# A change to a kernel

A Trainium2 kernel in raw Bass. Each change is traced through the code before it is run; then its result is given, and at the end why.

## The inputs

From the reference program:

~~~python
kernel_name = 'mk_flamingo_gated_d4_seqx_r8_309f21'
~~~

The reference program's inputs, by name, type and shape:

~~~text
x: float32 [2, 512, 128]
ctx_1024: float32 [2, 77, 128]
mask_Bx1xSxS2_if1: int32 [2, 1, 512, 77]
g_xattn: float32 [4]
g_ffn: float32 [4]
L0_xattn_w_sim: float32 [384]
L0_xattn_b_sim: float32 [1]
L0_xattn_W_qv: float32 [512, 128]
L0_xattn_b_qv: float32 [128]
L0_ffn_w1_shared: float32 [128, 512]
L0_ffn_w2_shared: float32 [512, 128]
L0_ffn_w1_routed: float32 [8, 128, 512]
L0_ffn_w2_routed: float32 [8, 512, 128]
L0_ffn_w_router: float32 [128, 8]
L1_xattn_Wq: float32 [128, 1024]
L1_xattn_Wk: float32 [128, 1024]
L1_xattn_Wv: float32 [128, 1024]
L1_xattn_Wo: float32 [1024, 128]
L1_ffn_w1: float32 [512, 128]
L1_ffn_b1: float32 [512]
L1_ffn_w2: float32 [128, 512]
L1_ffn_b2: float32 [128]
L2_xattn_Wq: float32 [128, 128]
L2_xattn_Wk: float32 [128, 128]
L2_xattn_Wv: float32 [128, 128]
L2_xattn_Wo: float32 [128, 128]
L2_xattn_bo: float32 [128]
L2_ffn_w_gate: float32 [512, 128]
L2_ffn_w_up: float32 [512, 128]
L2_ffn_w_down: float32 [128, 512]
L3_xattn_Wq: float32 [128, 128]
L3_xattn_bq: float32 [128]
L3_xattn_Wk: float32 [128, 128]
L3_xattn_bk: float32 [128]
L3_xattn_Wv: float32 [128, 128]
L3_xattn_bv: float32 [128]
L3_ffn_Wr: float32 [128, 8]
L3_ffn_br: float32 [8]
L3_ffn_W1: float32 [8, 128, 512]
L3_ffn_b1: float32 [8, 512]
L3_ffn_W2: float32 [8, 512, 128]
L3_ffn_b2: float32 [8, 128]
~~~

## The kernel

This version passes the check below. Parts that the changes do not touch are left out, as marked.

~~~python
from contextlib import ExitStack
import numpy as np
import concourse.bass as bass
from concourse import mybir
ALU = mybir.AluOpType
ACT = mybir.ActivationFunctionType
F32 = mybir.dt.float32
BF16 = mybir.dt.bfloat16
F32R = mybir.dt.float32r
I32 = mybir.dt.int32
U32 = mybir.dt.uint32
AX = mybir.AxisListType.X
RMAX = bass.bass_isa.ReduceOp.max
RADD = bass.bass_isa.ReduceOp.add
P = 128
B, SEQ, D = 2, 512, 128
TB = SEQ // P
T = B * TB
R = 77
E = 8
FF = 512
C = FF // P
H = 16
HR = H * R
CH = -(-HR // P)
HB = 512 // R
# ... lines 27 to 32 stand in the diff
MAGIC = 1.5 * 2.0 ** 23
# ... lines 34 to 37 left out
class Ring:
# ... lines 39 to 42 left out
    def bank(self, key):
        return self.banks[self.use[key][0]]
    def full(self, key):
        return self.full_sems[self.use[key][0]]
    def free(self, key):
        return self.free_sems[self.use[key][0]]
# ... lines 49 to 52 left out
    def filled(self, key):
        return self.full(key), self.use[key][1] + 1
    def freed(self, key):
        return self.free(key), self.use[key][1] + 1
def bank_keys():
    s = ["cb0"]
    o = []
# ... lines 60 to 81 stand in the diff
            if layer == "L2x" and n < B:
                s.append(("q2", n))
# ... lines 84 to 108 left out
def program(nc, a, out):
    ctx = ExitStack()
    with ctx:
        def sb(name, shape, dt=F32):
            return ctx.enter_context(nc.sbuf_tensor(name, shape, dt))
        def sem(name):
            return ctx.enter_context(nc.semaphore(name))
# ... lines 116 to 125 left out
        w_router = sb("w_router", [P, E])
        experts = sb("experts", [P, E + 1, 2, FF])
        wqT1 = sb("wqT1", [P, H * DH1 // P, D])
# ... lines 129 to 141 left out
        b1_3 = sb("b1_3", [P, E, C])
        ident = sb("ident", [P, P])
# ... lines 144 to 149 stand in the diff
        G = sb("G", [P, 8])
        m0 = sb("m0", [P, B, R])
        cb0 = sb("cb0_row", [1, B * R])
        m1 = sb("m1", [P, B, HR])
        n1 = sb("n1", [P, B, CH, D])
        kv2T = sb("kv2T", [P, 2, B * R])
        k2blk = sb("k2blk", [P, B, H, R])
        v2 = sb("v2", [P, B, CH, D])
# ... lines 158 to 173 left out
        ln = sb("ln", [P, T, D])
        lnT = sb("lnT", [P, T, P])
        lnTf = lnT[:, :, :].rearrange("p t n -> p (t n)")
        att_all = sb("att_all", [P, B * TB * (R + P)])
        att = att_all[:, 0:B * TB * R].rearrange("p (b t r) -> p b t r", b=B, t=TB)
        attT = att_all[0:R, B * TB * R:].rearrange("r (b n) -> r b n", b=B)
        amax = sb("amax", [P, B, TB])
        asum = sb("asum", [P, B, TB])
        hq_prod = sb("hq_prod", [P, 2, B, TB * P])
# ... lines 183 to 195 stand in the diff
        psums = sb("psums", [P, 4, 2, H])
# ... lines 197 to 203 left out
        sc3 = sb("sc3", [1, B, 8])
# ... lines 205 to 213 stand in the diff
            "p (w c r) -> p w c r", w=2, c=NK1)
        silu = pr[:, :, 0:FF]
# ... lines 216 to 224 left out
        w2s = acc[:, :, :, :].rearrange("p b t d -> p b (t d)")
# ... lines 226 to 231 stand in the diff
               hq_prod[:, :, :, :].rearrange("p w b n -> p (w b n)")[:, 0:HR]]
        b2_flat = m1[:, :, :].rearrange("p b n -> p (b n)")[0:1, 0:E * D]
# ... lines 234 to 239 left out
                        [sem(f"{name}{i}_free") for i in range(len(part))], keys)
# ... lines 241 to 248 stand in the diff
        const_ready = sem("const_ready")
        pool_step = sem("pool_step")
        dve_step = sem("dve_step")
# ... lines 252 to 260 stand in the diff
        wq_ready = sem("wq_ready")
# ... lines 262 to 271 left out
        gap_ready = sem("gap_ready")
        gap_exp = sem("gap_exp")
# ... lines 274 to 289 left out
        def ln_done(layer, b):
            return ln_ready, 2 * LAYERS.index(layer) + b + 1
        def lnT_done(layer, b):
            return TR.freed(("lnT", layer, b))
# ... lines 294 to 300 left out
        def _(sp):
            def ld(name, dst, src):
                sp.dma_start(dst, src).then_inc(ld_sem[name], 16)
# ... lines 304 to 318 left out
            ld("l2x", w2x[:, :, :], a["w2x"])
            ld("l2x", bo2[:, :], a["bo2"].partition_broadcast(P))
# ... lines 321 to 329 stand in the diff
            ld("l1f", b2_1[:, :], a["b2_1"].partition_broadcast(P))
            ld("l2f", fw_gu[:, :, :], a["fw_gu"])
            ld("l2f", fw_d[:, :, :], a["fw_d"])
# ... lines 333 to 339 stand in the diff
            ld("l3f", b2_flat, a["b2_3"])
            outr = out.rearrange("b (t p) d -> p (b t) d", p=P)
            for b in range(B):
                sp.wait_ge(x_final, b + 1)
                sp.dma_start(outr[:, b * TB:b * TB + TB, :], x[:, b * TB:b * TB + TB, :]).then_inc(stored, 16)
            sp.wait_ge(stored, 16 * B)
        @block.gpsimd
        def _(pool):
            pool.dma_start(gates[:, 0:4], a["g_xattn"].partition_broadcast(P)).then_inc(ld_sem["gates"], 16)
            pool.dma_start(gates[:, 4:8], a["g_ffn"].partition_broadcast(P)).then_inc(ld_sem["gates"], 16)
            pool.memset(ident[:, :], 0.0).then_inc(pool_step, 1)
            pool.memset(headmask[:, :], 1.0).then_inc(pool_step, 1)
            pool.memset(ones[:, :], 1.0)
            pool.memset(inv_seq[:, :], 1.0 / SEQ)
# ... lines 354 to 359 stand in the diff
            pool.affine_select(out=headmask[:, :], in_=headmask[:, :], compare_op=ALU.is_ge, fill=0.0,
                               base=0, pattern=[[-DH2, H]], channel_multiplier=1).then_inc(pool_step, 1)
            pool.wait_ge(pool_step, 3)
            pool.affine_select(out=headmask[:, :], in_=headmask[:, :], compare_op=ALU.is_ge, fill=0.0,
# ... lines 364 to 369 stand in the diff
            def add_bias(layer, bias, gate):
# ... lines 371 to 375 left out
                for b in range(B):
                    rows = x[:, b * TB:b * TB + TB, :]
# ... lines 378 to 380 left out
            def weight_totals():
                pool.wait_ge(wstat_ready, 1)
                pool.partition_all_reduce(wall[:, 0:2], wstat[:, 0:2], P, RMAX)
                pool.partition_all_reduce(wall[:, 2:5], wstat[:, 2:5], P, RADD).then_inc(wall_ready, 1)
            def normalise(layer):
                for n in range(T):
                    pool.wait_ge(p_recip, T * (layer == "L2x") + n + 1)
                    v = pr4[n % 4].rearrange("p (h r) -> p h r", h=H)
                    pool.tensor_tensor(v, v, psums[:, n % 4, 1, :].unsqueeze(2).to_broadcast([P, H, R]),
# ... lines 390 to 409 stand in the diff
                pool.partition_all_reduce(hall[:, i:i + 1], hmax[:, B * C + i:B * C + i + 1], P,
                                          RMAX).then_inc(amax_all, 1)
            pool.wait_ge(*loaded("l2x"))
# ... lines 413 to 415 left out
        def _(act):
            def copy_out(ring_, key, dst, src):
                act.wait_ge(*ring_.filled(key))
                act.activation(dst, src, ACT.Copy).then_inc(ring_.free(key), 1)
            def copy_chunks(key, dst, c0, c1):
                bank = TR.bank(key)
                act.wait_ge(*TR.filled(key))
                full = min(c1, HR // P)
                ins = act.activation(dst[:, c0:full, :],
                                     bank[:, 0:(full - c0) * P].rearrange("p (c k) -> p c k", k=P), ACT.Copy)
                if full < c1:
                    ins = act.activation(dst[0:HR - full * P, full, :],
                                         bank[0:HR - full * P, (full - c0) * P:(full - c0 + 1) * P], ACT.Copy)
                ins.then_inc(TR.free(key), 1)
            def transposed(layer, b):
                copy_out(TR, ("lnT", layer, b), lnTf[:, b * SEQ:b * SEQ + SEQ], TR.bank(("lnT", layer, b))[:, :])
# ... lines 432 to 436 left out
            def keys_values_1(w):
                for i in range(3):
                    n = min(3, NK1 - 3 * i)
                    copy_out(S, ("kv1", w, i), kv1T[:, w, 3 * i:3 * i + n, :],
                             S.bank(("kv1", w, i))[:, 0:n * B * R].rearrange("p (c r) -> p c r", c=n))
# ... lines 442 to 444 left out
            for b in range(B):
                act.wait_ge(*S.freed(("sim", b)))
                act.activation(att[:, b, :, :], att[:, b, :, :], ACT.Exp).then_inc(att_exp, 1)
# ... lines 448 to 463 stand in the diff
            act.wait_ge(*S.filled("k3"))
            act.activation(k3T[:, :], S.bank("k3")[:, 0:B * R], ACT.Identity, bias=b3x[:, 1:2]).then_inc(S.free("k3"), 1)
            for b in range(B):
                for i, (c0, c1) in enumerate(TCH):
                    copy_chunks(("n1", b, i), n1[:, b, :, :], c0, c1)
                if b == 0:
                    act.wait_ge(*S.filled("m3"))
# ... lines 471 to 496 stand in the diff
                    act.wait_ge(*S.freed((layer, n, len(HEADS) - 1)))
                    act.activation(pr4[n % 4], pr4[n % 4], ACT.Exp, scale=scale).then_inc(p_exp, 1)
# ... lines 499 to 565 left out
        def _(pe):
            def acquire(ring_, key):
                if ring_.reused(key):
                    pe.wait_ge(*ring_.freed_before(key))
                return ring_.bank(key)
            def transpose_rows(layer, b):
                key = ("lnT", layer, b)
                bank = acquire(TR, key)
                pe.wait_ge(*ln_done(layer, b))
                for t in range(TB):
                    ins = pe.transpose(bank[:, t * P:t * P + P], ln[:, b * TB + t, :], ident[:, :])
                ins.then_inc(TR.full(key), 1)
# ... lines 578 to 584 left out
            def transpose_chunks(key, src, c0, c1, id_):
                bank = acquire(TR, key)
                for c in range(c0, c1):
                    n = min(P, HR - c * P)
                    ins = pe.transpose(bank[0:n, (c - c0) * P:(c - c0 + 1) * P], src[:, c * P:c * P + n], id_[:, :])
                ins.then_inc(TR.full(key), 1)
# ... lines 591 to 597 stand in the diff
                    for c in range(3 * i, min(3 * i + 3, NK1)):
                        ins = pe.matmul(bank[:, (c - 3 * i) * B * R:(c - 3 * i + 1) * B * R],
                                        wkv1[:, w, c * P:c * P + P], ctxTf, start=True, stop=True)
                    ins.then_inc(S.full(("kv1", w, i)), 1)
# ... lines 602 to 607 left out
            for b in range(B):
                bank = acquire(S, ("sim", b))
                pe.wait_ge(*lnT_done("L0x", b))
                for t in range(TB):
                    o = bank[:, t * R:t * R + R]
# ... lines 613 to 620 stand in the diff
                    bank = acquire(S, key)
                    pe.wait_ge(*S.freed(("kv1", w, 2)))
                    for h in range(h0, h1):
                        p0, c = DH1 * (h // NK1), h % NK1
# ... lines 625 to 631 stand in the diff
                pe.matmul(bank[:, 0:1], ones[:, :], bat[:, b, 2:3], start=True, stop=True)
# ... lines 633 to 658 left out
            def m3_and_v3():
                bank = acquire(S, "m3")
                pe.wait_ge(*S.freed("k3"))
# ... lines 662 to 664 left out
                for b in range(B):
# ... lines 666 to 671 stand in the diff
            pe.matmul(bank[:, 0:B * R], w2x[:, 1, :], ctxTf, start=True, stop=True)
            pe.matmul(bank[:, B * R:2 * B * R], w2x[:, 2, :], ctxTf, start=True, stop=True).then_inc(S.full("kv2"), 1)
            pe.wait_ge(*loaded("l3x"))
            bank = acquire(S, "k3")
            pe.matmul(bank[:, 0:B * R], w3x[:, 1, :], ctxTf, start=True, stop=True).then_inc(S.full("k3"), 1)
            pe.wait_ge(*S.freed(("n1T", len(HALVES) - 1)))
            for b in range(B):
                for i, (c0, c1) in enumerate(TCH):
# ... lines 680 to 726 stand in the diff
# ... lines 727 to 895 left out
        def _(dve):
            steps = [0]
            def step(ins):
                steps[0] += 1
                ins.then_inc(dve_step, 1)
                dve.wait_ge(dve_step, steps[0])
# ... lines 902 to 933 left out
            dve.tensor_scalar(cb0[:, :], S.bank("cb0")[0:1, 0:B * R], b_sim[:, 0:1], None, ALU.add).then_inc(S.free("cb0"), 1)
            dve.wait_ge(*S.freed("cb0"))
            dve.wait_ge(*loaded("x1"))
            normalise("L0x", 1)
            dve.wait_ge(*loaded("mask"))
# ... lines 939 to 945 stand in the diff
                        return kv2T[:, w, b * R:b * R + R].unsqueeze(1).to_broadcast([P, H, R])
                    dve.tensor_tensor(k2blk[:, b, :, :], blocks(0), m, ALU.mult)
                    dve.tensor_tensor(v2T[b].rearrange("p (h r) -> p h r", h=H), blocks(1), m,
                                      ALU.mult).then_inc(v2T_ready, 1)
# ... lines 950 to 981 left out
            for b in range(B):
# ... lines 983 to 1019 stand in the diff
                for i, (w, op) in enumerate(((fw1[:, :], ALU.max), (flat(fw2), ALU.max), (fw_gu[:, 0, :], ALU.add),
                                             (fw_gu[:, 1, :], ALU.add), (flat(fw_d), ALU.add))):
                    ins = dve.tensor_reduce(wstat[:, i:i + 1], w, AX, op, apply_absolute_value=True)
                ins.then_inc(wstat_ready, 1)
            def weight_quantise():
# ... lines 1025 to 1038 left out
                for w, q in ((fw1[:, :], fw1q[:, :]), (flat(fw2), flat(fw2q)), (fw_gu[:, 0, :], guq[:, 0, :]),
# ... lines 1040 to 1070 stand in the diff
                    if n >= 4:
                        dve.wait_ge(*TR.filled(("pT", layer, n - 4, len(TCH) - 1)))
                    for i, (h0, h1) in enumerate(HEADS):
                        key = (layer, n, i)
                        v = S.bank(key)[:, 0:(h1 - h0) * R].rearrange("p (h r) -> p h r", h=h1 - h0)
                        dve.wait_ge(*S.filled(key))
# ... lines 1077 to 1084 stand in the diff
                        less_max(n + 1)
                    dve.wait_ge(p_exp, base + n + 1)
# ... lines 1087 to 1209 left out
            for b in range(B):
                rows, key = x[:, b * TB:b * TB + TB, :], ("L3f", b)
                dve.wait_ge(*O.filled(key))
                dve.scalar_tensor_tensor(rows, O.bank(key)[:, :].rearrange("p (t d) -> p t d", t=TB), G[:, 7:8],
                                         rows, ALU.mult, ALU.add).then_inc(x_final, 1)
def layout(i):
    def rows(w, n):
# ... lines 1217 to 1232 stand in the diff
        "b2_1": f["L1_ffn_b2"],
# ... lines 1234 to 1255 left out
~~~

## The check

Each version is built for the chip and then run in the instruction-level simulator with its race detector on. The run must end, and the outputs must be finite and agree with the reference within bounds. A version can fail by a data race, a semaphore race, a deadlock, NaN or inf, wrong values, a read of memory that it has not written, or a refusal by the build. The simulator fills memory that was never written with NaN and refuses most reads of bytes that still belong to an earlier tile.

## Change 1, to the kernel above

~~~diff
--- before.py
+++ after.py
@@ -27,6 +27,10 @@
 HEADS = [(h, min(h + HB, H)) for h in range(0, H, HB)]
 DH1, DH2 = 64, D // H
 NK1 = H * DH1 // P
+K2 = 2
+NB = (SEQ * B * K2 + E * (P - 1)) // P
+NW = E
+GRP = [(g, min(g + 4, NB)) for g in range(0, NB, 4)]
 HALVES = [(h, min(h + 3, half + H // 2)) for half in (0, H // 2) for h in range(half, half + H // 2, 3)]
 TCH = [(c, min(c + 4, CH)) for c in range(0, CH, 4)]
 EPS = 1e-5
@@ -60,22 +64,28 @@
     t = [("lnT", "L0x", b) for b in range(B)]
     s += [("kv1", 0, i) for i in range(3)]
     s += [("sim", b) for b in range(B)]
-    s += [("kv1", 1, i) for i in range(3)]
-    s += [("m1", i) for i in range(len(HALVES))]
     s += [("hc", b) for b in range(B)]
     t += [("aT0", b) for b in range(B)]
     s += [("hq", b) for b in range(B)]
     o += [("L0x", b) for b in range(B)]
+    t += [("lnT", "L0f", b) for b in range(B)]
+    s += [("router", b) for b in range(B)]
+    s += [("kv1", 1, i) for i in range(3)]
+    s += ["rank"]
+    s += [("m1", i) for i in range(len(HALVES))]
     s += [("n1T", i) for i in range(len(HALVES))]
     s += ["kv2", "k3", "m3", "v3"]
     t += [("n1", b, i) for b in range(B) for i in range(len(TCH))]
-    t += [("lnT", "L0f", b) for b in range(B)]
-    s += [("router", b) for b in range(B)]
+    s += [("sh", 0, c) for c in range(C)]
     t += [("v2", b, i) for b in range(B) for i in range(len(TCH))]
-    for b in range(B):
-        for e in range(E + 1):
-            s += [("h0", b, e, c) for c in range(C)]
-            o.append(("y0", b, e))
+    o += [("shy", 0)]
+    for g, (j0, j1) in enumerate(GRP):
+        t.append(("xgT", g))
+    for j in range(NB):
+        s.append(("bu", j))
+        o.append(("dn", j))
+    s += [("sh", 1, c) for c in range(C)]
+    o += [("shy", 1)]
     for layer in ("L1x", "L2x"):
         t += [("lnT", layer, b) for b in range(B)]
         for n in range(T):
@@ -144,6 +154,9 @@
         identb = sb("identb", [P, P], BF16)
         ones = sb("ones", [P, P])
         iota8 = sb("iota8", [P, E])
+        iotaj = sb("iotaj", [P, NB])
+        before = sb("before", [P, P], BF16)
+        onesb = sb("onesb", [P, P], BF16)
         headmask = sb("headmask", [P, H])
         inv_seq = sb("inv_seq", [P, 1])
         magic = sb("magic", [P, 1])
@@ -183,13 +196,21 @@
         hqT, prodT = hq_prod[:, 0, :, :], hq_prod[:, 1, :, :]
         bat = sb("bat", [P, B, 12])
         wb0 = sb("wb0", [P, B, D])
-        logits = sb("logits", [P, B, TB, E])
-        top = sb("top", [P, B, TB, 8])
-        topi = sb("topi", [P, B, TB, 8], U32)
-        topf = sb("topf", [P, B, TB, 8])
-        tw = sb("tw", [P, B, 4, TB])
-        cw = sb("cw", [P, B, TB, E])
-        cw2 = sb("cw2", [P, B, TB, E])
+        logits = sb("logits", [P, T, E])
+        top = sb("top", [P, T, 8])
+        topi = sb("topi", [P, T, 8], U32)
+        topf = sb("topf", [P, T, 8])
+        tw = sb("tw", [P, 3, T])
+        pw = sb("pw", [P, K2, T])
+        oh = sb("oh", [P, K2, T, E])
+        taken = sb("taken", [P, T, E], BF16)
+        nblk = sb("nblk", [P, 4, E])
+        slot = sb("slot", [P, T, E])
+        slots = sb("slots", [P, K2, T, E])
+        posf = sb("posf", [P, K2, T])
+        pos = sb("pos", [P, K2, T], U32)
+        eidf = sb("eidf", [P, NB])
+        eid = sb("eid", [P, NB], U32)
         hT = sb("hT", [P, 2, C, TB * P])
         acc = sb("acc", [P, B, TB, D])
         pmax = sb("pmax", [P, 4, H])
@@ -205,9 +226,6 @@
         top3 = sb("top3", [1, B, 8])
         top3i = sb("top3i", [1, B, 8], U32)
         b1s = sb("b1s", [P, B, C])
-        with ExitStack() as split:
-            w1S = split.enter_context(nc.sbuf_tensor("w1S", [P, 2, 2, FF], F32R))
-            lnS = split.enter_context(nc.sbuf_tensor("lnS", [P, 2, T * P], F32R))
         pr = sb("pr", [P, 3, HR])
         prT = sb("prT", [P, 2, CH, P])
         kv1T = hT[:, :, :, :].rearrange("p n c k -> p (n c k)")[:, 0:2 * NK1 * B * R].rearrange(
@@ -226,6 +244,14 @@
         ctxTf = ctxT[:, :, :].rearrange("p b r -> p (b r)")
         ex_flat = experts[:, :, :, :].rearrange("p e w n -> p (e w n)")
         b1_flat = b1_3[:, :, :].rearrange("p e c -> p (e c)")
+        xs = pr[:, :, :].rearrange("p n c -> p (n c)")[:, 0:NB * D].rearrange("p (j d) -> p j d", j=NB)
+        prTf = prT[:, :, :, :].rearrange("p n c k -> p (n c k)")
+        xgT = prTf[:, 0:2 * 4 * P].rearrange("p (g n) -> p g n", g=2)
+        hb = prTf[:, 2 * 4 * P:2 * 4 * P + 3 * C * P].rearrange("p (n c k) -> p n c k", n=3, c=C)
+        gy = ex_flat[:, 0:K2 * T * D].rearrange("p (k t d) -> p k t d", k=K2, t=T)
+        ysb = acc[:, 0, :, :]
+        zero = acc[:, 1, 0, :]
+        past = acc[:, 1, 1:3, :].rearrange("p a d -> p (a d)")[:, 0:NB * E].rearrange("p (j e) -> p j e", j=NB)
         nT = pr[:, 1:1 + B, :]
         pr4 = [pr[:, 0, :], pr[:, 1, :], pr[:, 2, :], att_all[:, 0:HR]]
         v2T = [wkv1[:, :, :].rearrange("p w n -> p (w n)")[:, 0:HR],
@@ -241,8 +267,10 @@
         S = ring("S", banks[0:4], s_keys)
         TR = ring("T", banks[4:6], t_keys)
         O = ring("O", banks[6:8], o_keys)
+        xg = nc.dram_tensor("xg", (NB * P, D), F32, kind="Internal").ap()
+        yg = nc.dram_tensor("yg", (NB * P, D), F32, kind="Internal").ap()
         DMAS = {"x0": 1, "x1": 1, "ctx": 4, "gates": 2, "l0x": 3, "wk1": 1, "l1x": 3, "l2x": 2, "l3x": 3, "mask": 1,
-                "l1f": 4, "l2f": 2, "l3f": 6, **{f"expert{k}": 2 for k in range(E + 1)}}
+                "l1f": 4, "l2f": 2, "l3f": 6, "shared": 2}
         ld_sem = {n: sem("loaded_" + n) for n in DMAS}
         def loaded(name):
             return ld_sem[name], 16 * DMAS[name]
@@ -252,9 +280,18 @@
         gates_ready = sem("gates_ready")
         m0_ready = sem("m0_ready")
         v2T_ready = sem("v2T_ready")
-        lnS_ready = sem("lnS_ready")
-        w1S_ready = sem("w1S_ready")
-        w1S_high = sem("w1S_high")
+        zero_ready = sem("zero_ready")
+        xg_zero = sem("xg_zero")
+        taken_ready = sem("taken_ready")
+        pos_ready = sem("pos_ready")
+        eid_ready = sem("eid_ready")
+        scattered = sem("scattered")
+        xs_loaded = [sem(f"xs{g}_loaded") for g in range(len(GRP))]
+        w_loaded = [sem(f"w{i}_loaded") for i in range(NW)]
+        ysb_full = sem("ysb_full")
+        y_stored = [sem(f"y{i}_stored") for i in range(4)]
+        gathered = [sem(f"gathered{t}") for t in range(T)]
+        combined = sem("combined")
         pen_ready = sem("pen_ready")
         wstat_ready = sem("wstat_ready")
         wall_ready = sem("wall_ready")
@@ -321,9 +358,11 @@
             ld("l3x", w3x[:, :, :], a["w3x"])
             ld("l3x", b3x[:, :], a["b3x"])
             ld("l3x", row_bv3[:, :], a["bv3"])
-            for k in range(E + 1):
-                ld(f"expert{k}", experts[:, k, 0, :], a["w1_0"][:, k, :])
-                ld(f"expert{k}", experts[:, k, 1, :], a["w2_0"][:, k, :])
+            ld("shared", experts[:, E, 0, :], a["w1_s"])
+            ld("shared", experts[:, E, 1, :], a["w2_s"])
+            sp.wait_ge(zero_ready, 1)
+            sp.dma_start(xg.rearrange("(j p) d -> p j d", p=P),
+                         zero.unsqueeze(1).to_broadcast([P, NB, D])).then_inc(xg_zero, 16)
             ld("l1f", fw1[:, :], a["fw1"])
             ld("l1f", fw2[:, :, :], a["fw2"])
             ld("l1f", fb1[:, :], a["fb1"])
@@ -333,7 +372,26 @@
             ld("l3f", wr3[:, :], a["wr3"])
             ld("l3f", br3[:, :], a["br3"])
             ld("l3f", b1_3[:, :, :], a["b1_3"])
-            sp.wait_ge(*O.filled(("y0", B - 1, E)))
+            def weights(j):
+                if j >= NW:
+                    sp.wait_ge(*O.filled(("dn", j - NW)))
+                e = sp.value_load(eid[0:1, j:j + 1], min_val=0, max_val=E - 1)
+                sp.dma_start(experts[:, j % NW, :, :].rearrange("p w n -> p (w n)"),
+                             a["w12_0"][bass.ds(e * P, P), :]).then_inc(w_loaded[j % NW], 16)
+            sp.wait_ge(eid_ready, 1)
+            for j in range(NW):
+                weights(j)
+            sp.wait_ge(scattered, 16 * K2 * T)
+            sp.wait_ge(*TR.filled(("n1", B - 1, len(TCH) - 1)))
+            for g, (j0, j1) in enumerate(GRP):
+                sp.dma_start(xs[:, j0:j1, :],
+                             xg[j0 * P:j1 * P, :].rearrange("(j p) d -> p j d", p=P)).then_inc(xs_loaded[g], 16)
+            for j in range(NB):
+                if j + NW < NB:
+                    weights(j + NW)
+                sp.wait_ge(ysb_full, j + 1)
+                sp.dma_start(yg[j * P:j * P + P, :], ysb[:, j % 4, :]).then_inc(y_stored[j % 4], 16)
+            sp.wait_ge(combined, B)
             ld("l3f", experts[:, 0:E, 0, :], a["w1_3"])
             ld("l3f", experts[:, 0:E, 1, :], a["w2_3"])
             sp.wait_ge(*O.filled(("L1x", B - 1)))
@@ -354,6 +412,7 @@
             pool.memset(magic[:, :], MAGIC)
             pool.iota(iota8[:, :], pattern=[[1, E]], base=0, channel_multiplier=0,
                       allow_small_or_imprecise_dtypes=True).then_inc(const_ready, 1)
+            pool.memset(zero, 0.0).then_inc(zero_ready, 1)
             pool.wait_ge(pool_step, 2)
             pool.affine_select(out=ident[:, :], in_=ident[:, :], compare_op=ALU.not_equal, fill=1.0,
                                base=0, pattern=[[-1, P]], channel_multiplier=1).then_inc(const_ready, 1)
@@ -364,6 +423,12 @@
                                base=DH2 - 1, pattern=[[DH2, H]], channel_multiplier=-1).then_inc(const_ready, 1)
             pool.wait_ge(const_ready, 2)
             pool.tensor_copy(identb[:, :], ident[:, :]).then_inc(const_ready, 1)
+            pool.iota(iotaj[:, :], pattern=[[1, NB]], base=0, channel_multiplier=0,
+                      allow_small_or_imprecise_dtypes=True).then_inc(const_ready, 1)
+            pool.memset(onesb[:, :], 1.0).then_inc(pool_step, 1)
+            pool.wait_ge(pool_step, 4)
+            pool.affine_select(out=before[:, :], in_=onesb[:, :], compare_op=ALU.is_ge, fill=0.0,
+                               base=-1, pattern=[[1, P]], channel_multiplier=-1).then_inc(const_ready, 1)
             for b in range(B):
                 pool.wait_ge(bmax_ready, b + 1)
                 pool.partition_all_reduce(bat[:, b, 1:2], bat[:, b, 0:1], P, RMAX).then_inc(bmax_all, 1)
@@ -390,20 +455,20 @@
                                        ALU.mult).then_inc(p_ready, 1)
             pool.wait_ge(*loaded("l0x"))
             add_bias("L0x", bqv0, 0)
-            for b in range(B):
-                for k in range(E + 1):
-                    n = b * (E + 1) + k
-                    pool.wait_ge(*loaded(f"expert{k}"))
-                    if n == 1:
-                        pool.wait_ge(*TR.filled(("n1", B - 1, len(TCH) - 1)))
-                    if n >= 2:
-                        pool.wait_ge(*S.filled(("h0", (n - 2) // (E + 1), (n - 2) % (E + 1), C - 1)))
-                    pool.tensor_copy(w1S[:, n % 2, 0, :], experts[:, k, 0, :]).then_inc(w1S_high, 1)
-                    pool.wait_ge(w1S_high, n + 1)
-                    pool.tensor_tensor(w1S[:, n % 2, 1, :], experts[:, k, 0, :], w1S[:, n % 2, 0, :],
-                                       ALU.subtract).then_inc(w1S_ready, 1)
-                    if n == 6:
-                        weight_totals()
+            pool.wait_ge(xg_zero, 16)
+            pool.wait_ge(pos_ready, 1)
+            for t in range(T):
+                for k in range(K2):
+                    pool.indirect_dma_start(out=xg, out_offset=bass.IndirectOffsetOnAxis(ap=pos[:, k, t:t + 1], axis=0),
+                                            in_=ln[:, t, :], in_offset=None).then_inc(scattered, 16)
+            weight_totals()
+            for i in range(4):
+                pool.wait_ge(y_stored[i], 16 * len(range(i, NB, 4)))
+            for t in range(T):
+                for k in range(K2):
+                    pool.indirect_dma_start(out=gy[:, k, t, :], out_offset=None, in_=yg,
+                                            in_offset=bass.IndirectOffsetOnAxis(ap=pos[:, k, t:t + 1], axis=0)
+                                            ).then_inc(gathered[t], 16)
             normalise("L1x")
             for i in range(2):
                 pool.wait_ge(amax_ready, i + 1)
@@ -448,16 +513,20 @@
                 act.wait_ge(bat_sub, b + 1)
                 act.activation(bat[:, b, 8:12], bat[:, b, 8:12], ACT.Exp,
                                accum_out=bat[:, b, 2:3]).then_inc(bat_exp, 1)
-            keys_values_1(1)
             def copy_heads(name, dst):
                 for i, (h0, h1) in enumerate(HALVES):
                     copy_out(S, (name, i), dst[:, :, h0 * R:h1 * R].rearrange("p b (h r) -> p h b r", r=R),
                              S.bank((name, i))[:, 0:(h1 - h0) * B * R].rearrange("p (h b r) -> p h b r", b=B, r=R))
+            for b in range(B):
+                copy_out(TR, ("aT0", b), attT[:, b, :], TR.bank(("aT0", b))[0:R, :])
+            for b in range(B):
+                copy_out(S, ("hq", b), hqT[:, b, :], S.bank(("hq", b))[:, :])
+            for b in range(B):
+                transposed("L0f", b)
+            keys_values_1(1)
+            act.wait_ge(gap_ready, 1)
+            act.activation(tw[:, 1, :], tw[:, 0, :], ACT.Exp).then_inc(gap_exp, 1)
             copy_heads("m1", m1)
-            for b in range(B):
-                copy_out(TR, ("aT0", b), attT[:, b, :], TR.bank(("aT0", b))[0:R, :])
-            for b in range(B):
-                copy_out(S, ("hq", b), hqT[:, b, :], S.bank(("hq", b))[:, :])
             copy_heads("n1T", nT)
             copy_out(S, "kv2", kv2T[:, :, :], S.bank("kv2")[:, 0:2 * B * R].rearrange("p (w r) -> p w r", w=2))
             act.wait_ge(*loaded("l3x"))
@@ -471,26 +540,32 @@
                     act.activation(cb3[:, :], S.bank("m3")[0:1, B * R:2 * B * R], ACT.Copy)
                     act.activation(m3[:, :], S.bank("m3")[:, 0:B * R], ACT.Copy).then_inc(S.free("m3"), 1)
                     copy_out(S, "v3", v3[:, :, :], S.bank("v3")[0:R, 0:B * D].rearrange("r (b d) -> r b d", b=B))
-            for b in range(B):
-                transposed("L0f", b)
-            for b in range(B):
-                act.wait_ge(gap_ready, b + 1)
-                act.activation(tw[:, b, 1, :], tw[:, b, 0, :], ACT.Exp).then_inc(gap_exp, 1)
-            for b in range(B):
-                for k in range(E + 1):
-                    n = b * (E + 1) + k
-                    for c in range(C):
-                        key = ("h0", b, k, c)
-                        act.wait_ge(*S.filled(key))
-                        if n >= 2 and c == 0:
-                            act.wait_ge(*O.filled(("y0", (n - 2) // (E + 1), (n - 2) % (E + 1))))
-                        act.activation(hT[:, n % 2, c, :], S.bank(key)[:, :], ACT.Silu).then_inc(S.free(key), 1)
-                    if b == 0 and k == 7:
-                        for bb in range(B):
-                            for j, (c0, c1) in enumerate(TCH):
-                                copy_chunks(("v2", bb, j), v2[:, bb, :, :], c0, c1)
-                    if b == B - 1 and k == 4:
-                        transposed("L1x", 0)
+            def shared(b):
+                for c in range(C):
+                    key = ("sh", b, c)
+                    act.wait_ge(*S.filled(key))
+                    act.activation(hT[:, b, c, :], S.bank(key)[:, :], ACT.Silu).then_inc(S.free(key), 1)
+            shared(0)
+            for bb in range(B):
+                for j, (c0, c1) in enumerate(TCH):
+                    copy_chunks(("v2", bb, j), v2[:, bb, :, :], c0, c1)
+            def group(g):
+                n = (GRP[g][1] - GRP[g][0]) * P
+                if g >= 2:
+                    act.wait_ge(*S.filled(("bu", GRP[g - 2][1] - 1)))
+                copy_out(TR, ("xgT", g), xgT[:, g % 2, 0:n], TR.bank(("xgT", g))[:, 0:n])
+            group(0)
+            for j in range(NB):
+                if j % 4 == 1 and j // 4 + 1 < len(GRP):
+                    group(j // 4 + 1)
+                key = ("bu", j)
+                act.wait_ge(*S.filled(key))
+                if j >= 3:
+                    act.wait_ge(*O.filled(("dn", j - 3)))
+                act.activation(hb[:, j % 3, :, :], S.bank(key)[:, :].rearrange("p (c k) -> p c k", c=C),
+                               ACT.Silu).then_inc(S.free(key), 1)
+            shared(1)
+            transposed("L1x", 0)
             def attention(layer, scale):
                 base = T * (layer == "L2x")
                 def exps(n):
@@ -591,7 +666,7 @@
             pe.wait_ge(*loaded("ctx"))
             bank = acquire(S, "cb0")
             pe.matmul(bank[0:1, 0:B * R], simw[:, 1:2], ctxTf, start=True, stop=True).then_inc(S.full("cb0"), 1)
-            pe.wait_ge(const_ready, 4)
+            pe.wait_ge(const_ready, 6)
             def keys_values_1(w):
                 for i in range(3):
                     bank = acquire(S, ("kv1", w, i))
@@ -613,8 +688,6 @@
                     pe.matmul(o, lnT[:, b * TB + t, :], m0[:, b, :], start=True, stop=False)
                     ins = pe.matmul(o, ones[0:1, :], cb0[:, b * R:b * R + R], start=False, stop=True)
                 ins.then_inc(S.full(("sim", b)), 1)
-            pe.wait_ge(*loaded("l1x"))
-            keys_values_1(1)
             def per_head(name, w, weight):
                 for i, (h0, h1) in enumerate(HALVES):
                     key = (name, i)
@@ -625,7 +698,6 @@
                         ins = pe.matmul(bank[:, (h - h0) * B * R:(h - h0 + 1) * B * R], weight[p0:p0 + DH1, c, :],
                                         kv1T[p0:p0 + DH1, w, c, :], start=True, stop=True)
                     ins.then_inc(S.full(key), 1)
-            per_head("m1", 0, wqT1)
             for b in range(B):
                 bank = acquire(S, ("hc", b))
                 pe.wait_ge(bat_exp, b + 1)
@@ -666,6 +738,26 @@
                     pe.matmul(bank[0:R, b * D:b * D + D], ctxT[:, b, :], w3x[:, 2, :], start=True, stop=False)
                     ins = pe.matmul(bank[0:R, b * D:b * D + D], ones[0:1, 0:R], row_bv3[:, :], start=False, stop=True)
                 ins.then_inc(S.full("v3"), 1)
+            for b in range(B):
+                transpose_rows("L0f", b)
+            for b in range(B):
+                bank = acquire(S, ("router", b))
+                pe.wait_ge(*lnT_done("L0f", b))
+                for t in range(TB):
+                    ins = pe.matmul(bank[:, t * E:t * E + E], lnT[:, b * TB + t, :], w_router[:, :], start=True, stop=True)
+                ins.then_inc(S.full(("router", b)), 1)
+            pe.wait_ge(*loaded("l1x"))
+            keys_values_1(1)
+            bank = acquire(S, "rank")
+            takenf = taken[:, :, :].rearrange("p t e -> p (t e)")
+            pe.wait_ge(taken_ready, 1)
+            pe.matmul(bank[:, 0:T * E], before[:, :], takenf, start=True, stop=False)
+            for i in range(1, T):
+                pe.matmul(bank[:, i * E:T * E], onesb[:, :], takenf[:, 0:(T - i) * E], start=False, stop=i == T - 1)
+            for t in range(T):
+                ins = pe.matmul(bank[:, T * E:T * E + E], onesb[:, :], taken[:, t, :], start=(t == 0), stop=(t == T - 1))
+            ins.then_inc(S.full("rank"), 1)
+            per_head("m1", 0, wqT1)
             per_head("n1T", 1, wo1)
             pe.wait_ge(*loaded("l2x"))
             bank = acquire(S, "kv2")
@@ -680,47 +772,59 @@
                     transpose_chunks(("n1", b, i), nT[:, b, :], c0, c1, ident)
                 if b == 0:
                     m3_and_v3()
-            for b in range(B):
-                transpose_rows("L0f", b)
-            for b in range(B):
-                bank = acquire(S, ("router", b))
-                pe.wait_ge(*lnT_done("L0f", b))
-                for t in range(TB):
-                    ins = pe.matmul(bank[:, t * E:t * E + E], lnT[:, b * TB + t, :], w_router[:, :], start=True, stop=True)
-                ins.then_inc(S.full(("router", b)), 1)
-            def expert_up(b, k):
-                n = b * (E + 1) + k
-                pe.wait_ge(lnS_ready, b + 1)
-                pe.wait_ge(w1S_ready, n + 1)
+            def shared_up(b):
                 for c in range(C):
-                    bank = acquire(S, ("h0", b, k, c))
-                    for i, (w, r) in enumerate(((0, 0), (0, 1), (1, 0))):
-                        ins = pe.matmul(bank[:, :], w1S[:, n % 2, w, c * P:c * P + P], lnS[:, r, b * SEQ:b * SEQ + SEQ],
-                                        start=(i == 0), stop=(i == 2))
-                    ins.then_inc(S.full(("h0", b, k, c)), 1)
-            def expert_down(b, k):
-                bank = acquire(O, ("y0", b, k))
-                pe.wait_ge(*S.freed(("h0", b, k, C - 1)))
+                    bank = acquire(S, ("sh", b, c))
+                    pe.matmul(bank[:, :], experts[:, E, 0, c * P:c * P + P], lnTf[:, b * SEQ:b * SEQ + SEQ],
+                              start=True, stop=True).then_inc(S.full(("sh", b, c)), 1)
+            def shared_down(b):
+                bank = acquire(O, ("shy", b))
+                pe.wait_ge(*S.freed(("sh", b, C - 1)))
                 for t in range(TB):
                     for c in range(C):
-                        ins = pe.matmul(bank[:, t * D:t * D + D], hT[:, (b * (E + 1) + k) % 2, c, t * P:t * P + P],
-                                        experts[:, k, 1, c * P:c * P + P], start=(c == 0), stop=(c == C - 1))
-                ins.then_inc(O.full(("y0", b, k)), 1)
-            order = [(b, k) for b in range(B) for k in range(E + 1)]
-            for i, (b, k) in enumerate(order):
-                if b == 0:
-                    pe.wait_ge(*loaded(f"expert{k}"))
-                expert_up(b, k)
-                if i >= 1:
-                    expert_down(*order[i - 1])
-                if b == 0 and k == 7:
-                    for bb in range(B):
-                        pe.wait_ge(v2T_ready, bb + 1)
-                        for j, (c0, c1) in enumerate(TCH):
-                            transpose_chunks(("v2", bb, j), v2T[bb], c0, c1, ident)
-                if b == B - 1 and k == 4:
-                    transpose_rows("L1x", 0)
-            expert_down(*order[-1])
+                        ins = pe.matmul(bank[:, t * D:t * D + D], hT[:, b, c, t * P:t * P + P],
+                                        experts[:, E, 1, c * P:c * P + P], start=(c == 0), stop=(c == C - 1))
+                ins.then_inc(O.full(("shy", b)), 1)
+            def group(g):
+                bank = acquire(TR, ("xgT", g))
+                pe.wait_ge(xs_loaded[g], 16)
+                for j in range(*GRP[g]):
+                    ins = pe.transpose(bank[:, (j % 4) * P:(j % 4 + 1) * P], xs[:, j, :], ident[:, :])
+                ins.then_inc(TR.full(("xgT", g)), 1)
+            def block_up(j):
+                bank = acquire(S, ("bu", j))
+                pe.wait_ge(*TR.freed(("xgT", j // 4)))
+                pe.wait_ge(w_loaded[j % NW], 16 * (j // NW + 1))
+                for c in range(C):
+                    ins = pe.matmul(bank[:, c * P:c * P + P], experts[:, j % NW, 0, c * P:c * P + P],
+                                    xgT[:, j // 4 % 2, j % 4 * P:(j % 4 + 1) * P], start=True, stop=True)
+                ins.then_inc(S.full(("bu", j)), 1)
+            def block_down(j):
+                bank = acquire(O, ("dn", j))
+                pe.wait_ge(*S.freed(("bu", j)))
+                for c in range(C):
+                    ins = pe.matmul(bank[:, 0:D], hb[:, j % 3, c, :], experts[:, j % NW, 1, c * P:c * P + P],
+                                    start=(c == 0), stop=(c == C - 1))
+                ins.then_inc(O.full(("dn", j)), 1)
+            pe.wait_ge(*loaded("shared"))
+            shared_up(0)
+            for bb in range(B):
+                pe.wait_ge(v2T_ready, bb + 1)
+                for j, (c0, c1) in enumerate(TCH):
+                    transpose_chunks(("v2", bb, j), v2T[bb], c0, c1, ident)
+            shared_down(0)
+            group(0)
+            for j in range(NB):
+                block_up(j)
+                if j % 4 == 1 and j // 4 + 1 < len(GRP):
+                    group(j // 4 + 1)
+                if j >= 2:
+                    block_down(j - 2)
+            block_down(NB - 2)
+            block_down(NB - 1)
+            shared_up(1)
+            shared_down(1)
+            transpose_rows("L1x", 0)
             def attention(layer):
                 def scores(n):
                     for i, (h0, h1) in enumerate(HEADS):
@@ -939,7 +1043,7 @@
             dve.tensor_scalar(penalty[:, :, :], mask[:, :, :], 0.0, MASKED, ALU.is_equal, ALU.mult).then_inc(pen_ready, 1)
             def head_blocks():
                 dve.wait_ge(*S.freed("kv2"))
-                dve.wait_ge(const_ready, 4)
+                dve.wait_ge(const_ready, 6)
                 for b in range(B):
                     m = headmask[:, :].unsqueeze(2).to_broadcast([P, H, R])
                     def blocks(w):
@@ -983,37 +1087,49 @@
                 dve.wait_ge(biased, b + 2)
                 update(("L0x", b), b, 0)
                 normalise("L0f", b)
-            dve.wait_ge(*TR.filled(("n1", B - 1, len(TCH) - 1)))
-            for b in range(B):
-                rows = slice(b * SEQ, b * SEQ + SEQ)
-                dve.wait_ge(*lnT_done("L0f", b))
-                step(dve.tensor_copy(lnS[:, 0, rows], lnTf[:, rows]))
-                dve.tensor_tensor(lnS[:, 1, rows], lnTf[:, rows], lnS[:, 0, rows], ALU.subtract).then_inc(lnS_ready, 1)
-            dve.wait_ge(const_ready, 4)
+            dve.wait_ge(const_ready, 6)
             for b in range(B):
                 key = ("router", b)
                 dve.wait_ge(*S.filled(key))
-                dve.tensor_copy(logits[:, b, :, :], S.bank(key)[:, 0:TB * E].rearrange("p (t e) -> p t e", t=TB)).then_inc(S.free(key), 1)
+                dve.tensor_copy(logits[:, b * TB:b * TB + TB, :],
+                                S.bank(key)[:, 0:TB * E].rearrange("p (t e) -> p t e", t=TB)).then_inc(S.free(key), 1)
                 dve.wait_ge(*S.freed(key))
-                for t in range(TB):
-                    ins = dve.max(top[:, b, t, :], logits[:, b, t, :])
+                for t in range(b * TB, b * TB + TB):
+                    ins = dve.max(top[:, t, :], logits[:, t, :])
                 step(ins)
-                for t in range(TB):
-                    dve.max_index(topi[:, b, t, :], top[:, b, t, :], logits[:, b, t, :])
-                dve.tensor_tensor(tw[:, b, 0, :], top[:, b, :, 1], top[:, b, :, 0], ALU.subtract).then_inc(gap_ready, 1)
-            for b in range(B):
-                step(dve.tensor_copy(topf[:, b, :, :], topi[:, b, :, :]))
-                dve.wait_ge(gap_exp, b + 1)
-                step(dve.tensor_scalar(tw[:, b, 2, :], tw[:, b, 1, :], 1.0, None, ALU.add))
-                step(dve.reciprocal(tw[:, b, 2, :], tw[:, b, 2, :]))
-                step(dve.tensor_tensor(tw[:, b, 3, :], tw[:, b, 1, :], tw[:, b, 2, :], ALU.mult))
-                for t in range(TB):
-                    dve.tensor_scalar(cw[:, b, t, :], iota8[:, :], topf[:, b, t, 0:1], tw[:, b, 2, t:t + 1],
-                                      ALU.is_equal, ALU.mult)
-                    ins = dve.tensor_scalar(cw2[:, b, t, :], iota8[:, :], topf[:, b, t, 1:2], tw[:, b, 3, t:t + 1],
-                                            ALU.is_equal, ALU.mult)
-                step(ins)
-                step(dve.tensor_tensor(cw[:, b, :, :], cw[:, b, :, :], cw2[:, b, :, :], ALU.add))
+                for t in range(b * TB, b * TB + TB):
+                    ins = dve.max_index(topi[:, t, :], top[:, t, :], logits[:, t, :])
+            step(ins)
+            step(dve.tensor_copy(topf[:, :, :], topi[:, :, :]))
+            step(dve.tensor_tensor(oh[:, :, :, :], iota8[:, :].unsqueeze(1).unsqueeze(1).to_broadcast([P, K2, T, E]),
+                                   topf[:, :, 0:K2].rearrange("p t k -> p k t").unsqueeze(3).to_broadcast([P, K2, T, E]),
+                                   ALU.is_equal))
+            dve.tensor_tensor(taken[:, :, :], oh[:, 0, :, :], oh[:, 1, :, :], ALU.add).then_inc(taken_ready, 1)
+            dve.tensor_tensor(tw[:, 0, :], top[:, :, 1], top[:, :, 0], ALU.subtract).then_inc(gap_ready, 1)
+            dve.wait_ge(*S.filled("rank"))
+            bank = S.bank("rank")
+            step(dve.tensor_scalar(nblk[:, 0, :], bank[:, T * E:T * E + E], P / 2 - 0.5, 1.0 / P, ALU.add, ALU.mult))
+            step(dve.tensor_scalar(nblk[:, 1, :], nblk[:, 0, :], MAGIC, MAGIC, ALU.add, ALU.subtract))
+            step(dve.tensor_tensor_scan(nblk[:, 2, :], ones[:, 0:E], nblk[:, 1, :], 0.0, ALU.mult, ALU.add))
+            step(dve.tensor_tensor(nblk[:, 3, :], nblk[:, 2, :], nblk[:, 1, :], ALU.subtract))
+            ins = dve.scalar_tensor_tensor(slot[:, :, :], nblk[:, 3, :].unsqueeze(1).to_broadcast([P, T, E]), float(P),
+                                           bank[:, 0:T * E].rearrange("p (t e) -> p t e", t=T), ALU.mult, ALU.add)
+            ins.then_inc(S.free("rank"), 1)
+            dve.wait_ge(*S.freed("rank"))
+            step(dve.tensor_tensor(slots[:, :, :, :], oh[:, :, :, :],
+                                   slot[:, :, :].unsqueeze(1).to_broadcast([P, K2, T, E]), ALU.mult))
+            step(dve.tensor_reduce(posf[:, :, :], slots[:, :, :, :], AX, ALU.add))
+            dve.tensor_copy(pos[:, :, :], posf[:, :, :]).then_inc(pos_ready, 1)
+            step(dve.tensor_tensor(past[:, :, :], nblk[:, 2, :].unsqueeze(1).to_broadcast([P, NB, E]),
+                                   iotaj[:, :].unsqueeze(2).to_broadcast([P, NB, E]), ALU.is_le))
+            step(dve.tensor_reduce(eidf[:, :], past[:, :, :], AX, ALU.add))
+            dve.tensor_scalar(eid[:, :], eidf[:, :], float(E - 1), None, ALU.min).then_inc(eid_ready, 1)
+            dve.wait_ge(gap_exp, 1)
+            step(dve.tensor_scalar(tw[:, 2, :], tw[:, 1, :], 1.0, None, ALU.add))
+            step(dve.reciprocal(tw[:, 2, :], tw[:, 2, :]))
+            dve.tensor_scalar(pw[:, 0, :], tw[:, 2, :], G[:, 4:5], None, ALU.mult)
+            dve.scalar_tensor_tensor(pw[:, 1, :], tw[:, 1, :], G[:, 4:5], tw[:, 2, :], ALU.mult, ALU.mult)
+            head_blocks()
             def weight_stats():
                 dve.wait_ge(*loaded("l1f"))
                 dve.wait_ge(*loaded("l2f"))
@@ -1040,31 +1156,38 @@
                              (fw_gu[:, 1, :], guq[:, 1, :]), (flat(fw_d), flat(dq))):
                     ins = dve.tensor_scalar(q, w, MAGIC, None, ALU.subtract)
                 ins.then_inc(wq_ready, 1)
-            for b in range(B):
-                for k in range(E + 1):
-                    key = ("y0", b, k)
-                    dve.wait_ge(*O.filled(key))
-                    y = O.bank(key)[:, :].rearrange("p (t d) -> p t d", t=TB)
-                    if k == 0:
-                        dve.tensor_copy(acc[:, b, :, :], y).then_inc(O.free(key), 1)
-                    else:
-                        dve.wait_ge(*O.freed(("y0", b, k - 1)))
-                        for t in range(TB):
-                            ins = dve.scalar_tensor_tensor(acc[:, b, t, :], y[:, t, :], cw[:, b, t, k - 1:k],
-                                                           acc[:, b, t, :], ALU.mult, ALU.add)
-                        ins.then_inc(O.free(key), 1)
-                    if b == 0 and k == 2:
-                        head_blocks()
-                    if b == 0 and k == 3:
-                        weight_stats()
-                    if b == 0 and k == 6:
-                        weight_quantise()
-                    if b == 1 and k == 2:
-                        normalise("L1x", 0)
-                dve.wait_ge(*O.freed(("y0", b, E)))
+            def add_shared(b):
+                key = ("shy", b)
                 rows = x[:, b * TB:b * TB + TB, :]
-                step(dve.scalar_tensor_tensor(rows, acc[:, b, :, :], G[:, 4:5], rows, ALU.mult, ALU.add))
-            normalise("L1x", 1)
+                dve.wait_ge(*O.filled(key))
+                dve.scalar_tensor_tensor(rows, O.bank(key)[:, :].rearrange("p (t d) -> p t d", t=TB), G[:, 4:5], rows,
+                                         ALU.mult, ALU.add).then_inc(O.free(key), 1)
+                dve.wait_ge(*O.freed(key))
+            def combine(b):
+                for t in range(b * TB, b * TB + TB):
+                    dve.wait_ge(gathered[t], 16 * K2)
+                    step(dve.scalar_tensor_tensor(x[:, t, :], gy[:, 0, t, :], pw[:, 0, t:t + 1], x[:, t, :],
+                                                  ALU.mult, ALU.add))
+                    ins = dve.scalar_tensor_tensor(x[:, t, :], gy[:, 1, t, :], pw[:, 1, t:t + 1], x[:, t, :],
+                                                   ALU.mult, ALU.add)
+                step(ins)
+                dve.sem_inc(combined, 1)
+                normalise("L1x", b)
+            add_shared(0)
+            for j in range(NB):
+                key = ("dn", j)
+                if j >= 4:
+                    dve.wait_ge(y_stored[j % 4], 16 * (j // 4))
+                dve.wait_ge(*O.filled(key))
+                dve.tensor_copy(ysb[:, j % 4, :], O.bank(key)[:, 0:D]).then_inc(O.free(key), 1)
+                dve.sem_inc(ysb_full, 1)
+                if j == 2:
+                    weight_stats()
+                if j == 8:
+                    weight_quantise()
+            add_shared(1)
+            combine(0)
+            combine(1)
             def attention(layer, finish):
                 base = T * (layer == "L2x")
                 def less_max(n):
@@ -1077,8 +1200,6 @@
                         step(dve.tensor_reduce(pmax[:, n % 4, h0:h1], v, AX, ALU.max))
                         dve.tensor_tensor(pr4[n % 4][:, h0 * R:h1 * R].rearrange("p (h r) -> p h r", h=h1 - h0), v,
                                           bc(pmax[:, n % 4, h0:h1], R), ALU.subtract).then_inc(S.free(key), 1)
-                if layer == "L1x":
-                    dve.wait_ge(*S.filled(("h0", B - 1, E, C - 1)))
                 less_max(0)
                 for n in range(T):
                     if 1 <= n < T - 1:
@@ -1217,16 +1338,16 @@
         return w.reshape(n, 128, -1).transpose(1, 0, 2)
     f = {k: np.asarray(v) for k, v in i.items()}
     c = f["ctx_1024"]
-    w1 = np.concatenate([f["L0_ffn_w1_shared"][None], f["L0_ffn_w1_routed"]])
-    w2 = np.concatenate([f["L0_ffn_w2_shared"][None], f["L0_ffn_w2_routed"]])
+    w2 = f["L0_ffn_w2_routed"].reshape(8, 4, 128, 128).transpose(0, 2, 1, 3).reshape(8, 128, 512)
     return {
         "x": f["x"], "mask": f["mask_Bx1xSxS2_if1"][:, 0],
         "ctxT": c.transpose(2, 0, 1), "ctx_rows": c.transpose(1, 0, 2),
         "g_xattn": f["g_xattn"], "g_ffn": f["g_ffn"],
         "simw": f["L0_xattn_w_sim"].reshape(3, 128).T, "b_sim": f["L0_xattn_b_sim"].reshape(1, 1),
         "wqv0": rows(f["L0_xattn_W_qv"], 4), "bqv0": f["L0_xattn_b_qv"],
-        "w_router": f["L0_ffn_w_router"], "w1_0": w1.transpose(1, 0, 2),
-        "w2_0": w2.reshape(9, 4, 128, 128).transpose(2, 0, 1, 3).reshape(128, 9, 512),
+        "w_router": f["L0_ffn_w_router"], "w1_s": f["L0_ffn_w1_shared"],
+        "w2_s": f["L0_ffn_w2_shared"].reshape(4, 128, 128).transpose(1, 0, 2).reshape(128, 512),
+        "w12_0": np.concatenate([f["L0_ffn_w1_routed"], w2], axis=2).reshape(8 * 128, 1024),
         "wqT1": rows(f["L1_xattn_Wq"].T, 8), "wk1": f["L1_xattn_Wk"], "wv1": f["L1_xattn_Wv"],
         "wo1": rows(f["L1_xattn_Wo"], 8),
         "fw1": f["L1_ffn_w1"].T, "fb1": f["L1_ffn_b1"].reshape(4, 128).T, "fw2": rows(f["L1_ffn_w2"].T, 4),
~~~

### Trace

1. The hunks, in order.
   - Constants: K2, NB, NW, GRP.
   - Ring keys: L0f, router, kv1(1) and rank move earlier. sh, shy, xgT, bu and dn replace h0 and y0.
   - Tensors: iotaj, before, onesb; routing tensors reshaped over T; pos, eid, slots, pw added; w1S and lnS removed.
   - Views: xs on pr, xgT and hb on prT, gy on experts, ysb, zero and past on acc.
   - DRAM xg and yg; new semaphores.
   - SP: zero fill, weight loads by register, xs loads, y stores.
   - Pool: constants, scatter, totals, gather.
   - ACT: moved copies, shared, group and block Silu.
   - PE: router moved, rank added, blocks replace experts.
   - DVE: routing, ysb copies, combine; the wait on h0 before attention is removed.
   - layout: w1_s, w2_s, w12_0.

2. Sizes. NB = (2048 + 8·127)//128 = 3064//128 = 23, the largest possible sum of per-expert ceilings. GRP has six groups, the last (20,23). xs needs 23·128 = 2944 of pr's 3·1232 = 3696. With CH = 10, prT holds 2560: xgT takes 1024 and hb 1536, which fits exactly. past needs 184 of 256. gy needs 2048 elements, which is expert slots 0 and 1. Every view fits.

3. Does the rank arithmetic hold? `before` keeps -1 - p + i ≥ 0, so p < i, an exclusive prefix. The loop adds tile t-i into tile t for i = 1..7. Columns 64..71 take the total. That second group's start=True clears written bits of the bank, but by the PSUM page of the Trainium skill it clears bits and not data, and the first group is then finished. Block count: (n + 63.5)/128 rounded gives 0 for n=0, 1 for 1 and 128 (1.496), 2 for 129 (1.504). The scan minus itself gives block starts; past counts ends ≤ j, clipped to 7. Positions are unique and below 2944. Values hold.

4. Ring order. PE issues L0f transposes, router, kv1(1), rank, m1, n1T, kv2, k3, n1 with m3 and v3, sh0, v2, shy0, xgT and blocks, sh1, L1x. This matches s, t and o. ACT copies aT0, hq, L0f, kv1(1), the gap exp, m1, n1T, kv2, k3, n1, sh0, v2, then groups. The gap exp needs DVE routing up to gap_ready, which needs only router. DVE's rank wait needs PE past kv1(1), which ACT frees first. head_blocks needs kv2 freed, and DVE has freed rank by then. No cycle appears.

5. SP and Pool progress. For j = 0 SP waits dn 0, loads weight 8 into slot 0, then waits ysb_full ≥ 1. At j = 14 it loads weight 22 into slot 6 after dn 14. From j = 15 only stores remain. PE's wait for weight 22 is w_loaded[6] ≥ 16·3 = 48, the third load there (6, 14, 22). DVE at j = 8 runs weight_quantise, whose wait lines are left out; weight_totals stands behind the scatters only, not behind the gathers, so Pool can reach it. The l3f count is wr3, br3, b1_3, two experts and b2_flat, six. Progress closes.

6. Constants. const_ready increments are iota8, ident, headmask, identb, iotaj and before, six, matching the waits of 6. pool_step reaches 4 with onesb, before `affine_select` reads it. onesb is therefore complete before const_ready 6.

7. Overlays. xs goes into pr only after the last n1 transposes, the last readers of nT. hT overlays kv1T; shared(0) writes after sh0, which PE issues behind n1T, and the tensor engine page says matmuls complete in order. gy overwrites slots 0 and 1 after every y_stored count, for i = 0..3: 96, 96, 96, 80, so all dn are past, if each store really follows its copy. The dropped wait before attention protected w1S; now every dn fill is seen by DVE before less_max(0), covering xs reads. The l3f expert loads wait for `combined`, whose increment follows `step(ins)`, a completed wait. These close.

8. DRAM. Scatters wait xg_zero ≥ 16 and pos_ready. xs loads wait scattered ≥ 16·2·8 = 256, the full total. Gathers wait all stores. Empty slots hold zeros, so no NaN arises. The scatters are unordered against each other, but rows are distinct; whether a checker treats each as a write of the whole of xg is not shown.

9. The ysb handoff. The writing line is `dve.tensor_copy(ysb[:, j % 4, :], O.bank(key)[:, 0:D]).then_inc(O.free(key), 1)`, followed at once by `dve.sem_inc(ysb_full, 1)`. SP does `sp.wait_ge(ysb_full, j + 1)` and then stores ysb[:, j % 4, :] to yg. Is the increment tied to the copy's completion? The copy's own increment goes to O.free, not to ysb_full. By the PSUM page of the Trainium skill, a semaphore op is a sequencer instruction; the sequencer waits only for earlier instructions to be dispatched, so such an increment can fire while the copy is in flight.

10. Searching for a line between them that closes it: none. add_shared waits `O.freed(key)` after its write and combine uses `step(ins)` before its `sem_inc`; the ysb loop has neither. At j = 0: DVE waits dn 0, dispatches the copy, bumps ysb_full to 1; SP, possibly already parked there, issues the DMA of slot 0. The copy's write of ysb[:, 0, :] and the DMA's read are ordered by nothing. SP waits on no O.free semaphore in this loop. At j = 4 the wait y_stored[0] ≥ 16 orders the next write after the earlier read, but not this read after its write. At j = 22 it is the same for slot 2. The fault repeats for all 23 blocks.

11. Weighing. The ordering gap of steps 9 and 10 is present on every schedule, because no happens-before edge exists whatever the timing. If the store did run early at j = 0 it would also read ysb bytes never written. The remaining doubt is whether the builder makes `sem_inc` wait for earlier engine work, which the printed lines do not show. The forecast is a data race on ysb between the VectorE copy and the store to yg.

Verdict before the run: it fails with a data race (chance of passing: 17 in 100).

### Result

The version failed with a data race.

~~~text
RaceCondition: Single-core race (core 0)
READ(acc) without proper synchronization with prior op WRITE(acc) which is DVE instruction #166, but this READ is only synchronized with DVE instructions through #165. The current op is SDMA packets on HWDGE queue of SP (qSPDynamicHW) engines 0,1,2,3,4,5,6,7,8,9,10,11,12,13,14,15 (#46 on engine 0).
Prior Instruction I-3099 : DVE TensorCopy wait:S[O1_full]>=2 out=[dt.float32@acc_set:[[1024, 128], [1, 128]]] in=[dt.float32@bank7_set:[[512, 128], [1, 128]]]  update:S[O1_free]++1
Current Instruction I-239 :  SP DMACopy wait:S[ysb_full]>=1 out=[dt.float32@yg_set:[[128, 128], [1, 128]]] in=[dt.float32@acc_set:[[1024, 128], [1, 128]]] queue=qSPDynamicHW mode=Copy oob_is_err=True cce_op=AluOpType.bypass single_packet=False ant_dge_precooked=True  update:S[y0_stored]+=16
~~~

## Trying a fix

Steps 9 and 10 found it: the WRITE, DVE #166, is the `TensorCopy` updating `O1_free`; the READ is the store of `acc` (`ysb`) waiting on `ysb_full` >= 1, synchronized only through #165. `sem_inc(ysb_full, 1)` must wait for the copy's completion; `combine` already does.

~~~diff
--- before.py
+++ after.py
@@ -1181,4 +1181,5 @@
                 dve.wait_ge(*O.filled(key))
                 dve.tensor_copy(ysb[:, j % 4, :], O.bank(key)[:, 0:D]).then_inc(O.free(key), 1)
+                dve.wait_ge(*O.freed(key))
                 dve.sem_inc(ysb_full, 1)
                 if j == 2:
~~~

The copy raises `O.free(key)` on completion, and the added wait holds the bump of `ysb_full` until then, so every one of the 23 stores is ordered after its copy. The wait depends only on that copy, so no cycle or count changes. The remaining risk is a fault hidden so far: the indirect scatters and gathers through `xg` and `yg`, or an overlay in left-out lines. A pass is more likely than not. Chance of passing: 75 in 100.

The patched version passed the check.

The pass confirms that waiting on the copy's own increment before `sem_inc` closes the race; the patched version was not run on a chip. The patch cures the fault and keeps the whole change. It gives up one overlap: VectorE's queue holds at each copy until it completes. The wait could instead stand on the SP side, before the store, as `sp.wait_ge(*O.freed(("dn", j)))` in place of the wait on `ysb_full`.

## Why change 1 failed

The deciding rule is on the Trainium skill's PSUM page: semaphore ops are sequencer instructions, and the sequencer waits for earlier instructions to be dispatched, not to complete. Before the change VectorE alone wrote and read `acc` in the expert loop, behind waits on `O.freed`; no DMA stored from it. By that page the fault is real on a chip too: the store can send stale bytes of `ysb` to `yg`.

The trace in hindsight. Two side remarks are false, and neither bears on the verdict. Step 1 says that kv1(1) and rank move earlier; in the diff the kv1(1) keys move later, behind hc, hq and router, and rank is a new key. Step 3 says that the scan minus itself gives the block starts; the code subtracts the block counts `nblk[:, 1, :]` from the scan. Steps 9 and 10 decided it, and they hold.

Step 11 left open whether `sem_inc` waits for earlier engine work; the result shows that the checker gives it no such edge. Step 7 left open whether each store follows its copy, which the patched version supplies.

Step 8 left open whether the checker objects to scatters that nothing orders; the patched version keeps them and passes, so the simulator accepts them. Step 5 rested on left-out lines of weight_quantise; the patched version keeps that call and ends.

To carry over. When a change hands a buffer from a compute engine to a DMA or to another engine, check that the semaphore the reader's queue waits on is raised by the producing instruction itself or a later compute instruction of its engine, or by an instruction of any engine, a `sem_inc` included, that stands behind a wait for the producer's completion or behind an explicit drain of the producer's engine.
